# Second layer norm of the per-tile feed-forward chain divided between VectorE and GpSimd

A Trainium2 kernel in raw Bass, reviewed for correctness before it was run.

## The reference

~~~python
import numpy as np
import jax
import jax.numpy as jnp
def _softmax(x, axis=-1):
    return jax.nn.softmax(x, axis=axis)
def _gelu(x):
    return jax.nn.gelu(x, approximate=True)
def _silu(x):
    return jax.nn.silu(x)
def _sigmoid(x):
    return jax.nn.sigmoid(x)
def _layernorm(x, axis=-1, eps=1e-05):
    m = jnp.mean(x, axis=axis, keepdims=True)
    v = jnp.var(x, axis=axis, keepdims=True)
    return (x - m) / jnp.sqrt(v + eps)
def _scatter_add(tgt, idx, src, axis=0):
    return tgt.at[idx].add(src)
def _segment_sum(src, seg, n):
    return jax.ops.segment_sum(src, seg, n)
kernel_name = 'mk_seq_postln_d1_jaxref_r8_f908d2'
def setup_inputs(seed: int=0):
    np.random.seed(seed)
    _w = jnp.asarray
    def _L0_attn_setup():
        import jax, jax.numpy as jnp
        import numpy as np
        B, S, H, N, D = (2, 256, 128, 16, 64)
        PAD = -30000.0
        key = jax.random.key(seed)
        kx, kqkv, kout, krpe = jax.random.split(key, 4)
        x = jax.random.normal(kx, (B, S, H), jnp.float32)
        qkv = jax.random.normal(kqkv, (H, 3, N, D), jnp.float32) * H ** (-0.5)
        out_w = jax.random.normal(kout, (N, D, H), jnp.float32) * (N * D) ** (-0.5)
        rpe_bias = jax.random.normal(krpe, (N, S), jnp.float32) * 0.02
        return {'x': x, 'qkv': qkv, 'out_w': out_w, 'rpe_bias': rpe_bias}
    _L0_attn_in = _L0_attn_setup()
    def _L0_ffn_setup():
        import jax, jax.numpy as jnp
        import numpy as np
        DIM = 128
        def _reference_tuple_inner(x, W_r, W_k, W_v, mu_r, mu_k):
            B, T, C = x.shape
            x_prev = jnp.concatenate([jnp.zeros((B, 1, C), x.dtype), x[:, :-1, :]], axis=1)
            xr = mu_r * x + (1.0 - mu_r) * x_prev
            xk = mu_k * x + (1.0 - mu_k) * x_prev
            r = jax.nn.sigmoid(jnp.einsum('btc,dc->btd', xr, W_r))
            k = jnp.einsum('btc,dc->btd', xk, W_k)
            k_act = jnp.square(jax.nn.relu(k))
            out = r * jnp.einsum('btc,dc->btd', k_act, W_v)
            new_state = x[:, -1, :]
            return (out, new_state)
        key = jax.random.key(seed)
        ks = jax.random.split(key, 6)
        B, T, C = (8, 256, DIM)
        x = jax.random.normal(ks[0], (B, T, C), dtype=jnp.float32)
        s = 1.0 / np.sqrt(C)
        W_r = jax.random.uniform(ks[1], (C, C), jnp.float32, -s, s)
        W_k = jax.random.uniform(ks[2], (C, C), jnp.float32, -s, s)
        W_v = jax.random.uniform(ks[3], (C, C), jnp.float32, -s, s)
        mu_r = jax.random.uniform(ks[4], (C,), jnp.float32)
        mu_k = jax.random.uniform(ks[5], (C,), jnp.float32)
        return {'x': x, 'W_r': W_r, 'W_k': W_k, 'W_v': W_v, 'mu_r': mu_r, 'mu_k': mu_k}
    _L0_ffn_in = _L0_ffn_setup()
    _d = {'L0_attn_x': _L0_attn_in['x'], 'L0_attn_qkv': _L0_attn_in['qkv'], 'L0_attn_out_w': _L0_attn_in['out_w'], 'L0_attn_rpe_bias': _L0_attn_in['rpe_bias'], 'L0_ffn_W_r': _L0_ffn_in['W_r'], 'L0_ffn_W_k': _L0_ffn_in['W_k'], 'L0_ffn_W_v': _L0_ffn_in['W_v'], 'L0_ffn_mu_r': _L0_ffn_in['mu_r'], 'L0_ffn_mu_k': _L0_ffn_in['mu_k']}
    _x0 = _d['L0_attn_x']
    _d['L0_attn_x'] = jax.random.normal(jax.random.fold_in(jax.random.key(seed), 1), (4, 1024, 128), dtype=_x0.dtype)
    del _x0
    return _d
def reference(L0_attn_x, L0_attn_qkv, L0_attn_out_w, L0_attn_rpe_bias, L0_ffn_W_r, L0_ffn_W_k, L0_ffn_W_v, L0_ffn_mu_r, L0_ffn_mu_k):
    def _L0_attn_ref(x, qkv, out_w, rpe_bias):
        import jax, jax.numpy as jnp
        import numpy as np
        B, S, H, N, D = (2, 256, 128, 16, 64)
        PAD = -30000.0
        q, k, v = jnp.einsum('bsx,xMnd->Mbnsd', x, qkv)
        s = x.shape[1]
        a = jnp.einsum('bnsd,bntd->bnst', q, k) * q.shape[-1] ** (-0.5)
        cum = jnp.cumsum(rpe_bias[:, :s], axis=-1)
        rel = jnp.arange(s)[:, None] - jnp.arange(s)[None, :]
        bias = jnp.where(rel >= 0, cum[:, jnp.clip(rel, 0)], PAD)
        a = jax.nn.softmax(a + bias, axis=-1)
        mix = jnp.einsum('bnst,bntd->bnsd', a, v)
        return jnp.einsum('bnsd,ndx->bsx', mix, out_w)
    def _L0_ffn_ref(x, W_r, W_k, W_v, mu_r, mu_k):
        import jax, jax.numpy as jnp
        import numpy as np
        DIM = 128
        def _reference_tuple_inner(x, W_r, W_k, W_v, mu_r, mu_k):
            B, T, C = x.shape
            x_prev = jnp.concatenate([jnp.zeros((B, 1, C), x.dtype), x[:, :-1, :]], axis=1)
            xr = mu_r * x + (1.0 - mu_r) * x_prev
            xk = mu_k * x + (1.0 - mu_k) * x_prev
            r = jax.nn.sigmoid(jnp.einsum('btc,dc->btd', xr, W_r))
            k = jnp.einsum('btc,dc->btd', xk, W_k)
            k_act = jnp.square(jax.nn.relu(k))
            out = r * jnp.einsum('btc,dc->btd', k_act, W_v)
            new_state = x[:, -1, :]
            return (out, new_state)
        return _reference_tuple_inner(x, W_r, W_k, W_v, mu_r, mu_k)[0]
    x = L0_attn_x
    x = _layernorm(x + _L0_attn_ref(x, L0_attn_qkv, L0_attn_out_w, L0_attn_rpe_bias), axis=-1)
    x = _layernorm(x + _L0_ffn_ref(x, L0_ffn_W_r, L0_ffn_W_k, L0_ffn_W_v, L0_ffn_mu_r, L0_ffn_mu_k), axis=-1)
    return x
_drawn_inputs = setup_inputs
def setup_inputs(seed=0):
    import zlib
    import numpy as np
    out = dict(_drawn_inputs(seed))
    spreads = {}
    factors = {'L0_attn_rpe_bias': 6.542, 'L0_ffn_W_r': 3.161, 'L0_ffn_mu_r': 6.247}
    for name, (base, spread) in spreads.items():
        noise = np.random.default_rng([zlib.crc32(name.encode()), seed]).standard_normal(out[name].shape)
        drawn = base * np.exp(spread * noise) if base else spread * noise
        out[name] = jnp.asarray(drawn.astype(out[name].dtype))
    for name, factor in factors.items():
        out[name] = (out[name] * factor).astype(out[name].dtype)
    return out
~~~

## The kernel before

This version passed the check below.

Parts that the change does not touch are left out, as marked.

~~~python
import concourse.bass as bass
from concourse import mybir
from contextlib import ExitStack
F32 = mybir.dt.float32
F32R = mybir.dt.float32r
ALU = mybir.AluOpType
ACT = mybir.ActivationFunctionType
BATCH, SEQ, C = 4, 1024, 128
HEADS, D, SPAN = 16, 64, 256
P = 128
PAIRS = HEADS // 2
PAIR_STEPS = BATCH * PAIRS
TILES = SEQ // P
GROUP = 4
NEAR = SPAN + P
FAR = SEQ - NEAR
BANK = 512
SHORTEST = 256
MASKED = 30000.0
EPS = 1e-5
SCALE = -(D ** -0.5)
ROWS = [(h, i) for g in range(TILES // GROUP) for h in range(2) for i in range(GROUP * g, GROUP * g + GROUP)]
NROWS = len(ROWS)
LEAD = 4
PSLOTS = 8
def bank_list():
    out = []
    for r, (_, i) in enumerate(ROWS):
        for b0 in range(0, i + 1, 4):
            out.append((r, b0, min(4, i + 1 - b0)))
    return out
def score_at(r):
    if r < NROWS // 2:
        return BANK * (r % 4)
    width = P * (ROWS[r][1] + 1)
    return SEQ * (r % 2) + ((SEQ - width) // 2 if width - BANK < SHORTEST else 0)
def score_end(r):
    return score_at(r) + P * (ROWS[r][1] + 1 if ROWS[r][1] >= GROUP else GROUP)
def rows_since(r):
    return next(k for k in range(1, NROWS)
                if score_at((r - k) % NROWS) < score_end(r) and score_at(r) < score_end((r - k) % NROWS))
BANKS = bank_list()
NBANKS = len(BANKS)
EVACUATOR = "010110010100010101110111"
def evacuated(engine, k):
    return sum(int(c) == engine for c in EVACUATOR[:k + 1])
EVACUATED = [evacuated(engine, NBANKS) for engine in range(2)]
PROJ_SLOTS = (2, 3, 5, 7, 10, 15)
NPROJ = len(PROJ_SLOTS)
OUT_PROJ, LN1_RSTD, LN1 = 0, 1, 2
X1_T, SHIFT = 4, 4
X1_BANK = 4
LATE_SLOT = 8
RK_PROJ, GATE = 9, 11
V_PROJ, LN2_RSTD, LN2 = 12, 15, 15
TILE_MATMULS = (OUT_PROJ, RK_PROJ, V_PROJ)
WIDE = 4
MIX_FAR = (2, 5)
MIX_NEAR = 11
TILE_LAG = PAIRS + 1
CH = 13
INV_READY = (4, 13)
INV_BANK = (5, 21)
def build(nc, x, qkv, out_w, rpe, w_r, w_k, w_v, mu_r, mu_k, out):
    seq_d = nc.dram_tensor("bias_by_distance", (HEADS, 4 * P), F32, kind="Internal").ap()
    toeplitz = bass.AP(seq_d.tensor, 0, [[4 * P, HEADS], [1, P], [1, NEAR]])
    mix_d = nc.dram_tensor("mix_transposed", (PAIR_STEPS, P, SEQ), F32, kind="Internal").ap()
    inv_d = nc.dram_tensor("inverse_sums", (2, 2, 2 * GROUP, P), F32, kind="Internal").ap()
    xt_d = nc.dram_tensor("x_transposed", (BATCH, P, SEQ), F32, kind="Internal").ap()
    x_tiles = x.rearrange("b (t p) c -> p (b t) c", p=P)
    x_rows = x.rearrange("b s c -> (b s) c")
    out_rows = out.rearrange("b s c -> (b s) c")
    qkv_pairs = qkv.rearrange("c m (r h) d -> r c m (h d)", h=2)
    wo_pairs = out_w.rearrange("(r h) d c -> (h d) r c", h=2)
    with ExitStack() as ctx:
        def sb(name, shape, dt=F32):
            return ctx.enter_context(nc.sbuf_tensor(name, shape, dt))
        def ps(name, shape):
            return ctx.enter_context(nc.psum_tensor(name, shape, F32))
        def sem(name):
            return ctx.enter_context(nc.semaphore(name))
        ident = sb("ident", [P, P])
        wo = sb("wo", [P, PAIRS, C])
        w_t = sb("w_t", [P, 3, C])
        mu = sb("mu", [P, 4])
        eps = sb("eps", [P, 1])
        one = sb("one", [P, 1])
        x_cur = sb("x_cur", [P, SEQ])
        w_cur = [sb(f"w_cur{a}", [P, 3, P]) for a in range(2)]
        q_hi, q_lo, k_hi, k_lo = (sb(n, [P, SEQ], F32R) for n in ("q_hi", "q_lo", "k_hi", "k_lo"))
        v_pair = [sb(f"v_pair{a}", [P, TILES, P]) for a in range(2)]
        stacks = [sb(f"stacks{a}", [P, 6, SEQ], F32R) for a in range(2)]
        table = [sb(f"table{a}", [P, 2, SEQ]) for a in range(2)]
        prob = sb("prob", [P, PSLOTS, SEQ])
# ... lines 95 to 103 left out
        y1 = sb("y1", [P, C])
        o_tile = sb("o_tile", [P, C])
        x1 = sb("x1", [P, C])
        x1_t = sb("x1_t", [P, 1 + SEQ])
        shift = sb("shift", [P, 2, P])
        xr_t = sb("xr_t", [P, P])
        xk_t = sb("xk_t", [P, P])
        gate1, k_act, y2 = xr_t, xk_t, y1
        y3, gate = shift[:, 0, :], shift[:, 1, :]
        stats = sb("stats", [P, 2, 6])
        mv = sb("mv", [P, 2, 2])
        lnv = sb("lnv", [P, 2])
        rstd = sb("rstd", [P, 2])
        mix_last = [stacks[0][:, k, :].bitcast(F32) for k in range(6)] + [table[0][:, 0, :]]
        x_last = x_cur[:, :].rearrange("p (t c) -> p t c", c=C)
        y1_l, x1_l, shr_l, shk_l, xr_l, xk_l, gate_l, k_l = (prob[:, k, :] for k in range(8))
        y3_l, o_l = shr_l, shk_l
        stats_l = sb("stats_last", [P, 2, TILES, 6])
        mv_l = sb("mv_last", [P, 2, TILES, 2])
        lnv_l = sb("lnv_last", [P, 2, TILES])
# ... lines 124 to 203 left out
        def _(sp):
            sp.dma_start(rpe_in, rpe).then_inc(s_in_rpe, 16)
            sp.dma_start(x_in[:, 0:TILES, :], x_tiles[:, 0:TILES, :]).then_inc(s_in_x[0], 16)
            sp.dma_start(w_cur[0][:, :, :], qkv_pairs[0, :, :, :]).then_inc(s_w[0], 16)
            sp.dma_start(x_in[:, TILES:, :], x_tiles[:, TILES:, :]).then_inc(s_in_x[1], 16)
            def stack_q(n, h, done, cols=slice(0, SEQ)):
                own, dst = slice(D * h, D * h + D), q_st(h, n)
# ... lines 211 to 234 left out
            stack_k(0, 0, s_stack[0], second)
            sp.wait_ge(s_xt, BATCH - 1)
            for b in range(1, BATCH):
                sp.dma_start(xt_d[b, :, :], x_t[b - 1]).then_inc(s_xt_dram, 16)
# ... lines 239 to 241 left out
            def load_x_transposed(b):
                sp.wait_ge(s_proj, NPROJ * PAIRS * b)
                if b == 1:
                    sp.wait_ge(s_xt_dram, 16 * (BATCH - 1))
                sp.dma_start(x_cur[:, :], xt_d[b, :, :]).then_inc(s_x, 16)
            def store_mix(n, g):
# ... lines 248 to 260 left out
            def tile_loads(e):
                sp.wait_ge(s_chain, CH * e + 1)
                sp.dma_start(x_res[:, :], x_rows[e * P:e * P + P, :]).then_inc(s_xres, 16)
                for g in range(2):
                    sp.wait_ge(s_mix_d[g], 16 * PAIRS * (e // TILES + 1) + 16)
                tiles = mix_d.rearrange("(b r) d (t s) -> b t d r s", r=PAIRS, s=P)
                sp.dma_start(mix_tile[:, :, :], tiles[e // TILES, e % TILES, :, :, :]).then_inc(s_mixt, 16)
            def tile_store(e):
                sp.wait_ge(s_chain, CH * e + 2 * CH)
                sp.dma_start(out_rows[e * P:e * P + P, :], o_tile[:, :]).then_inc(s_store, 16)
            def load_mix_last(first, end):
                for g in range(2):
                    sp.wait_ge(s_mix_d[g], 16 * (PAIR_STEPS - PAIRS + end) + 16)
                for k in range(first, end):
                    sp.dma_start(mix_last[k], mix_d[PAIR_STEPS - PAIRS + k, :, :]).then_inc(last["mix_loaded"], 16)
            def step(n, prev, tile_too, more):
                if more and n > 0:
                    sp.wait_ge(s_biased, NROWS * n + 2)
                if more:
                    load_table(n + 1)
                if n + 2 < PAIR_STEPS:
                    load_weights(n + 2)
                if prev:
# ... lines 284 to 290 left out
                else:
                    sp.wait_ge(s_x, 16 * BATCH)
                    sp.wait_ge(s_proj, NPROJ * PAIR_STEPS)
                    sp.dma_start(x_last, x_tiles[:, TILES * (BATCH - 1):, :]).then_inc(last["x_loaded"], 16)
                    sp.wait_ge(s_biased, NROWS * n + 2)
                    load_mix_last(0, PAIRS - 2)
# ... lines 297 to 300 left out
                if more:
                    sp.wait_ge(s_lo, 4 * n + 8)
                    for h in range(2):
                        stack_k(n + 1, h, s_stack[h])
                if n + 1 >= TILE_LAG:
                    tile_loads(n + 1 - TILE_LAG)
                if not more:
                    load_mix_last(PAIRS - 2, PAIRS - 1)
                store_mix(n, 0) if more else None
                store_inverse(n, 1)
                if (n + 2) % PAIRS == 0 and n + 2 < PAIR_STEPS:
                    load_x_transposed((n + 2) // PAIRS)
                if tile_too:
                    tile_store(n - TILE_LAG)
            drive(step)
            spread_inverse(PAIR_STEPS - 1, 1)
            tile_store(PAIR_STEPS - TILE_LAG)
            for w in range(TILES // WIDE):
                sp.wait_ge(last["out"], w + 1)
                sp.dma_start(out.rearrange("b (t p) c -> b p t c", p=P)[BATCH - 1, :, WIDE * w:WIDE * (w + 1), :],
                             o_l[:, WIDE * P * w:WIDE * P * (w + 1)].rearrange("p (t c) -> p t c", c=C))\
                    .then_inc(last["stored"], 16)
            sp.wait_ge(last["stored"], 16 * TILES // WIDE)
            sp.wait_ge(s_store, 16 * (BATCH - 1) * TILES + 16)
        @block.gpsimd
        def _(pool):
            pool.memset(ident[:, :], 0.0).then_inc(s_const, 1)
            pool.wait_ge(s_const, 1)
            pool.affine_select(out=ident[:, :], in_=ident[:, :], compare_op=ALU.not_equal, fill=1.0, base=0,
                               pattern=[[-1, P]], channel_multiplier=1).then_inc(s_const, 1)
            pool.memset(above, 1.0).then_inc(s_const, 1)
            pool.wait_ge(s_const, 3)
            pool.affine_select(out=above, in_=above, compare_op=ALU.is_gt, fill=0.0, base=0,
                               pattern=[[P, 2], [-1, SPAN]], channel_multiplier=1).then_inc(s_const, 1)
            for a in range(2):
                pool.memset(table[a][:, :, NEAR:], 0.0).then_inc(s_zero, 1)
            pool.memset(x1_t[:, 0:1], 0.0).then_inc(s_zero, 1)
            pool.memset(eps[:, :], EPS).then_inc(s_zero, 1)
            pool.memset(one[:, :], 1.0).then_inc(s_zero, 1)
            for w in range(TILES // WIDE):
                cols = columns(w)
                pool.wait_ge(last["relu_k"], w + 1)
                nc.gpsimd.tensor_tensor(k_l[:, cols], k_l[:, cols], k_l[:, cols], ALU.mult)\
                    .then_inc(last["k_squared"], 1)
        @block.scalar
        def _(act):
            nc.scalar.preload_act_table_set("natural_log_exp_and_others")
            for a, w in enumerate((w_r, w_k, w_v)):
                act.dma_start(w_raw[:, a, :], w).then_inc(s_in_w, 16)
            act.dma_start(w_cur[1][:, :, :], qkv_pairs[1, :, :, :]).then_inc(s_w[1], 16)
            for a, m in enumerate((mu_r, mu_k)):
                act.dma_start(mu[:, a:a + 1], m.rearrange("(c a) -> c a", a=1)).then_inc(s_in_mu, 16)
            act.dma_start(wo[:, :, :], wo_pairs).then_inc(s_in_w, 16)
            def copy_x(b):
                act.wait_ge(s_setup_t, b + 2)
                nc.scalar.activation(x_t[b - 1], ps_s[0], ACT.Copy).then_inc(s_xt, 1)
            def project(m, c):
                if c == 0 and m > 0:
                    if m == 1:
                        act.wait_ge(s_first, 96)
                    for h in range(2):
                        act.wait_ge(s_stack[h], 96 * m)
                act.wait_ge(s_proj, NPROJ * m + c + 1)
                if c < 4:
                    which, at = chunk_of(m, c)
                    dst, scale = ((q_hi, SCALE), (k_hi, 1.0))[which]
                    half = slice(512 * at, 512 * at + 512)
                    nc.scalar.activation(dst[:, half], proj_bank(m, c), ACT.Copy, scale=scale).then_inc(s_hi, 1)
                else:
                    half = slice(4 * (c - 4), 4 * (c - 4) + 4)
                    if c == 4 and m >= 2:
                        act.wait_ge(s_pv, 2 * m)
                    nc.scalar.activation(v_pair[m % 2][:, half, :],
                                         proj_bank(m, c).rearrange("p (t d) -> p t d", d=P), ACT.Copy).then_inc(s_v, 1)
            def exps(n, r):
                width = P * (ROWS[r][1] + 1)
                act.wait_ge(s_biased, NROWS * n + r + 3)
                if n > 0 and r % (2 * GROUP) == 0:
                    act.wait_ge(s_inv, 2 * n - 1 + r // (2 * GROUP))
# ... lines 380 to 382 left out
            def evacuate(n, k, tile_too):
# ... lines 384 to 387 left out
                if n == 0 and r == 3 * GROUP:
                    act.wait_ge(s_xt_dram, 16 * (BATCH - 1))
                act.wait_ge(s_tr, NBANKS * (n + 1) + k + 1)
                if k == X1_BANK and tile_too:
                    at = 1 + (n - TILE_LAG) % TILES * P
                    nc.scalar.activation(x1_t[:, at:at + P], ps_t[k % 2][:, P:2 * P], ACT.Copy).then_inc(s_x1t, 1)
                if k == INV_BANK[1]:
# ... lines 395 to 397 left out
                nc.scalar.activation(pt[h][g][:, b0:b0 + nb, P * (i % GROUP):P * (i % GROUP) + P],
                                     ps_t[k % 2][:, 0:nb * P].rearrange("p (b s) -> p b s", s=P),
                                     ACT.Copy).then_inc(s_ev[1], 1)
            def tile_step(n, slot):
                e = n - TILE_LAG
                for which, at in ((0, LN1_RSTD), (1, LN2_RSTD)):
                    if slot == at:
                        act.wait_ge(s_chain, CH * (e + 1) + (3 if which == 0 else 12))
                        nc.scalar.activation(lnv[:, which:which + 1], mv[:, which, 1:2], ACT.Ln,
                                             bias=eps[:, 0:1]).then_inc(s_ln, 1)
                        act.wait_ge(s_ln, 2 * e + which + 1)
                        nc.scalar.activation(rstd[:, which:which + 1], lnv[:, which:which + 1], ACT.Exp,
                                             scale=-0.5).then_inc(s_rstd, 1)
                if slot == RK_PROJ:
                    act.wait_ge(s_e6, e + 1)
                    nc.scalar.activation(gate, ps_m[:, 0:P], ACT.Exp, scale=-1.0)
                    nc.scalar.activation(k_act[:, :], ps_m[:, P:2 * P], ACT.Relu).then_inc(s_sig, 1)
            act.wait_ge(s_setup_t, 2)
            nc.scalar.activation(x_cur[:, SEQ // 2:], ps_s[0][:, SEQ // 2:], ACT.Copy).then_inc(s_x, 16)
# ... lines 417 to 442 left out
            def ln_rstd(which, w):
                tiles = slice(WIDE * w, WIDE * (w + 1))
                act.wait_ge(last[f"mv{which + 1}"], w + 1)
                nc.scalar.activation(lnv_l[:, which, tiles], mv_l[:, which, tiles, 1], ACT.Ln, bias=eps[:, 0:1])\
                    .then_inc(last[f"ln{which + 1}"], 1)
                act.wait_ge(last[f"ln{which + 1}"], w + 1)
                nc.scalar.activation(rstd_l[:, which, tiles], lnv_l[:, which, tiles], ACT.Exp, scale=-0.5)\
                    .then_inc(last[f"rstd{which + 1}"], 1)
            def copy_x1(w):
                cols = columns(w)
                act.wait_ge(s_chain, CH * ((BATCH - 1) * TILES) + 6)
                act.wait_ge(last["x1_transposed"], w + 1)
                nc.scalar.activation(x1_t[:, 1 + cols.start:1 + cols.stop], ps_s[1][:, cols], ACT.Copy)\
                    .then_inc(last["x1_t"], 1)
            def relu_and_gate(w):
                cols = columns(w)
                act.wait_ge(last["rk_projected"], w + 1)
                nc.scalar.activation(k_l[:, cols], ps_t[w][:, :], ACT.Relu).then_inc(last["relu_k"], 1)
                nc.scalar.activation(gate_l[:, cols], ps_s[0][:, cols], ACT.Abs).then_inc(last["gate"], 1)
                act.wait_ge(last["gate"], 4 * w + 1)
                nc.scalar.activation(gate_l[:, cols], gate_l[:, cols], ACT.Exp, scale=-1.0).then_inc(last["gate"], 1)
                act.wait_ge(last["gate"], 4 * w + 2)
                nc.scalar.activation(gate_l[:, cols], gate_l[:, cols], ACT.Ln, bias=one[:, 0:1])\
                    .then_inc(last["gate"], 1)
                act.wait_ge(last["log_gate"], w + 1)
                nc.scalar.activation(gate_l[:, cols], gate_l[:, cols], ACT.Exp).then_inc(last["gate"], 1)
            tile_step(PAIR_STEPS, LN1_RSTD)
            ln_rstd(0, 0)
            act.wait_ge(s_e4, 1)
            at = 1 + (TILES - 1) * P
            nc.scalar.activation(x1_t[:, at:at + P], ps_m[:, 0:P], ACT.Copy).then_inc(s_x1t, 1)
            copy_x1(0)
            ln_rstd(0, 1)
# ... lines 476 to 483 left out
        def _(dve):
# ... lines 485 to 508 left out
            def bias(n, r):
# ... lines 510 to 516 left out
                nc.vector.tensor_tensor_reduce(prob[:, r % PSLOTS, 0:width],
                                               ps_rows[:, score_at(r):score_at(r) + width],
                                               table[n % 2][:, h, 0:width][:, ::-1], 1.0, 3.0e38, ALU.add, ALU.min,
                                               low[:, r:r + 1]).then_inc(s_biased, 1)
            def invert(n, g):
# ... lines 522 to 526 left out
            def evacuate(n, k):
# ... lines 528 to 531 left out
                if n == 0 and r == 3 * GROUP:
                    dve.wait_ge(s_xt_dram, 16 * (BATCH - 1))
                dve.wait_ge(s_tr, NBANKS * (n + 1) + k + 1)
                if k == INV_BANK[0]:
# ... lines 536 to 540 left out
            def store_mix(n, g):
                dve.wait_ge(s_pv, 2 * n + g + 3)
                dve.wait_ge(s_mix_d[g], 16 * n + 16)
                dve.wait_ge(s_inv_all[g], 32 * n + 32)
                nc.vector.tensor_tensor(mix_sb[g][:, :], ps_o[:, :], inv_all[g][:, :], ALU.mult).then_inc(s_o, 1)
            def tile_step(n, slot):
                e = n - TILE_LAG
                def link(ins, k):
                    ins.then_inc(s_chain, 1)
                    dve.wait_ge(s_chain, CH * (e + 1) + k)
                if slot == OUT_PROJ:
                    dve.wait_ge(s_e1, e + 1)
                    dve.wait_ge(s_xres, 16 * e + 16)
                    link(nc.vector.tensor_tensor(y1[:, :], ps_m[:, 0:C], x_res[:, :], ALU.add), 1)
                    link(nc.vector.bn_stats(stats[:, 0, :], y1[:, :]), 2)
                    nc.vector.bn_aggr(mv[:, 0, :], stats[:, 0, :]).then_inc(s_chain, 1)
                if slot == LN1:
                    dve.wait_ge(s_rstd, 2 * e + 1)
                    nc.vector.tensor_scalar(x1[:, :], y1[:, :], mv[:, 0, 0:1], rstd[:, 0:1],
                                            ALU.subtract, ALU.mult).then_inc(s_chain, 1)
                if slot == SHIFT:
                    dve.wait_ge(s_x1t, e + 1)
                    at = e % TILES * P
                    for a in range(2):
                        ins = nc.vector.tensor_scalar(shift[:, a, :], x1_t[:, at:at + P], mu[:, 2 + a:3 + a], None,
                                                      ALU.mult)
                    link(ins, 5)
                    for a, dst in enumerate((xr_t, xk_t)):
                        ins = nc.vector.scalar_tensor_tensor(out=dst[:, :], in0=x1_t[:, 1 + at:1 + at + P], scalar=mu[:, a:a + 1],
                                                             in1=shift[:, a, :], op0=ALU.mult, op1=ALU.add)
                    ins.then_inc(s_chain, 1)
                if slot == RK_PROJ:
                    dve.wait_ge(s_sig, e + 1)
                    nc.vector.tensor_tensor(k_act[:, :], k_act[:, :], k_act[:, :], ALU.mult)
                    nc.vector.tensor_scalar(gate1[:, :], gate, 1.0, None, ALU.add).then_inc(s_chain, 1)
                if slot == GATE:
                    dve.wait_ge(s_chain, CH * (e + 1) + 7)
                    nc.vector.reciprocal(gate, gate1[:, :]).then_inc(s_chain, 1)
                if slot == V_PROJ:
                    dve.wait_ge(s_e8, e + 1)
                    dve.wait_ge(s_chain, CH * (e + 1) + 8)
                    link(nc.vector.tensor_tensor(y2[:, :], ps_m[:, 0:C], gate, ALU.mult), 9)
                    link(nc.vector.tensor_tensor(y3, y2[:, :], x1[:, :], ALU.add), 10)
                    link(nc.vector.bn_stats(stats[:, 1, :], y3), 11)
                    nc.vector.bn_aggr(mv[:, 1, :], stats[:, 1, :]).then_inc(s_chain, 1)
                if slot == LN2:
                    dve.wait_ge(s_rstd, 2 * e + 2)
                    dve.wait_ge(s_store, 16 * e + 16)
                    nc.vector.tensor_scalar(o_tile[:, :], y3, mv[:, 1, 0:1], rstd[:, 1:2],
                                            ALU.subtract, ALU.mult).then_inc(s_chain, 1)
            for c in range(4):
                project(0, c)
            for r in range(LEAD):
                bias(0, r)
            dve.wait_ge(s_wt, 1)
            nc.vector.tensor_copy(w_t[:, :, :], ps_t[0][:, 0:3 * P].rearrange("p (a n) -> p a n", a=3)).then_inc(s_wt, 1)
            dve.wait_ge(s_in_mu, 32)
            nc.vector.tensor_scalar(mu[:, 2:4], mu[:, 0:2], -1.0, 1.0, ALU.mult, ALU.add).then_inc(s_mu, 1)
            def empty_banks(n, slot):
                for k in range(NBANKS):
                    if BANKS[k][0] == slot and EVACUATOR[k] == "0":
                        evacuate(n, k)
            def step(n, prev, tile_too, more):
                for slot in range(NROWS):
                    if slot == LATE_SLOT:
                        empty_banks(n, slot)
                    for row in rows_ahead(n, more, slot):
                        bias(*row)
                    if tile_too and slot == GATE:
                        tile_step(n, slot)
                    if slot in INV_READY:
                        invert(n, INV_READY.index(slot))
                    if more and slot in PROJ_SLOTS[:4]:
                        project(n + 1, PROJ_SLOTS.index(slot))
                    if slot != LATE_SLOT:
                        empty_banks(n, slot)
                    if prev and slot == MIX_FAR[1] + 1:
                        store_mix(n - 1, 1)
                    if slot == MIX_NEAR + 1:
                        store_mix(n, 0)
                    if tile_too and slot != GATE:
                        tile_step(n, slot)
            drive(step)
            def add_residual(w):
                cols = columns(w)
                dve.wait_ge(s_tr, NBANKS * (PAIR_STEPS + 1))
                dve.wait_ge(last["x_loaded"], 16)
                dve.wait_ge(last["out_projected"], w + 1)
                nc.vector.tensor_tensor(y1_l[:, cols], ps_s[0][:, cols], x_cur[:, cols], ALU.add)\
                    .then_inc(last["part1"], 1)
            def each(w):
                return range(WIDE * w, WIDE * (w + 1))
            def norm_stats(which, w, y):
# ... lines 634 to 637 left out
                for t in each(w):
                    ins = nc.vector.bn_aggr(mv_l[:, which, t, :], stats_l[:, which, t, :])
                ins.then_inc(last[f"mv{which + 1}"], 1)
            def normed(which, w, y, dst, done):
                dve.wait_ge(last[f"rstd{which + 1}"], w + 1)
                for t in each(w):
                    ins = nc.vector.tensor_scalar(dst[:, P * t:P * t + P], y[:, P * t:P * t + P],
                                                  mv_l[:, which, t, 0:1], rstd_l[:, which, t:t + 1],
                                                  ALU.subtract, ALU.mult)
                ins.then_inc(done, 1)
            def add_last_pair(w):
                cols = columns(w)
                dve.wait_ge(last["pair_projected"], w + 1)
                dve.wait_ge(last["part1"], w + 1)
                nc.vector.tensor_tensor(y1_l[:, cols], ps_s[1][:, cols], y1_l[:, cols], ALU.add)\
                    .then_inc(last["y1"], 1)
                dve.wait_ge(last["y1"], w + 1)
                norm_stats(0, w, y1_l)
            def shift_tokens(w):
                cols = columns(w)
                dve.wait_ge(last["x1_t"], w + 1)
                for a, dst in enumerate((shr_l, shk_l)):
                    ins = nc.vector.tensor_scalar(dst[:, cols], x1_t[:, cols], mu[:, 2 + a:3 + a], None, ALU.mult)
                ins.then_inc(last["shifted"], 1)
                dve.wait_ge(last["shifted"], w + 1)
                for a, (dst, shifted) in enumerate(((xr_l, shr_l), (xk_l, shk_l))):
                    ins = nc.vector.scalar_tensor_tensor(out=dst[:, cols], in0=x1_t[:, 1 + cols.start:1 + cols.stop],
                                                         scalar=mu[:, a:a + 1], in1=shifted[:, cols],
                                                         op0=ALU.mult, op1=ALU.add)
                ins.then_inc(last["xrk"], 1)
            def log_gate(w):
                cols = columns(w)
                dve.wait_ge(last["gate"], 4 * w + 3)
                nc.vector.scalar_tensor_tensor(out=gate_l[:, cols], in0=ps_s[0][:, cols], scalar=0.0,
                                               in1=gate_l[:, cols], op0=ALU.min, op1=ALU.subtract)\
                    .then_inc(last["log_gate"], 1)
            def gated_sum(w):
                cols = columns(w)
                dve.wait_ge(last["v_projected"], w + 1)
                dve.wait_ge(last["gate"], 4 * w + 4)
                nc.vector.tensor_tensor(y1_l[:, cols], ps_s[1][:, cols], gate_l[:, cols], ALU.mult)\
                    .then_inc(last["y2"], 1)
                dve.wait_ge(last["y2"], w + 1)
                nc.vector.tensor_tensor(y3_l[:, cols], y1_l[:, cols], x1_l[:, cols], ALU.add)\
                    .then_inc(last["y3"], 1)
                dve.wait_ge(last["y3"], w + 1)
                norm_stats(1, w, y3_l)
            for slot in sorted({OUT_PROJ, LN1}):
                tile_step(PAIR_STEPS, slot)
            add_residual(0)
            add_last_pair(0)
            normed(0, 0, y1_l, x1_l, last["x1"])
            store_mix(PAIR_STEPS - 1, 1)
            tile_step(PAIR_STEPS, SHIFT)
            shift_tokens(0)
            add_residual(1)
            add_last_pair(1)
            normed(0, 1, y1_l, x1_l, last["x1"])
            for slot in sorted({RK_PROJ, GATE}):
                tile_step(PAIR_STEPS, slot)
            shift_tokens(1)
            log_gate(0)
            tile_step(PAIR_STEPS, V_PROJ)
            gated_sum(0)
            tile_step(PAIR_STEPS, LN2)
            log_gate(1)
            normed(1, 0, y3_l, o_l, last["out"])
            gated_sum(1)
            normed(1, 1, y3_l, o_l, last["out"])
        @block.tensor
        def _(pe):
            pe.wait_ge(s_const, 2)
            pe.wait_ge(s_in_rpe, 16)
            for a in range(2):
                ins = nc.tensor.transpose(ps_t[0][:, HEADS * a:HEADS * a + HEADS],
                                          pt[0][0][0:HEADS, 0, P * a:P * a + P], ident[0:HEADS, 0:HEADS])
            ins.then_inc(s_rpe_t, 1)
            def transpose_x(b, first=0, end=TILES):
                pe.wait_ge(s_in_x[min(b, 1)], 16)
                if b == 1:
                    pe.wait_ge(s_x_first, 1)
                    pe.wait_ge(s_x, 16)
                if b > 1:
                    pe.wait_ge(s_xt, b - 1)
                for t in range(first, end):
                    ins = nc.tensor.transpose(ps_s[0][:, P * t:P * t + P], x_in[:, TILES * b + t, :], ident[:, :])
                ins.then_inc(s_setup_t, 1)
            transpose_x(0, 0, GROUP)
            transpose_x(0, GROUP, TILES)
            pe.wait_ge(s_rpe_t, 2)
            pe.wait_ge(s_const, 4)
            for a in range(2):
                ins = nc.tensor.matmul(ps_t[1][0:HEADS, 0:SPAN], rpe_t[:, a, :], above[:, a, :],
                                       start=(a == 0), stop=(a == 1))
            ins.then_inc(s_seq_mm, 1)
            def wait_chunk(m, c):
                if 0 <= c < 4:
                    pe.wait_ge(s_lo, 4 * m + c + 1)
                else:
                    pe.wait_ge(s_v, 2 * m + (c - 3 if c > 0 else 0))
            def wait_tile(e, matmuls):
                if matmuls in (0, 1):
                    pe.wait_ge(s_chain, CH * (e + matmuls) + (9 if matmuls == 0 else 1))
                elif matmuls == 2:
                    pe.wait_ge(s_sig, e + 1)
                else:
                    pe.wait_ge(s_chain, CH * (e + 1) + 9)
            def project(m, c, tile_too):
                if c == 0:
# ... lines 747 to 787 left out
            def transpose(n, r, tile_too):
                pe.wait_ge(s_exp, NROWS * n + r + 1)
                for k in (k for k in range(NBANKS) if BANKS[k][0] == r):
# ... lines 791 to 802 left out
                    if k == X1_BANK and tile_too:
                        pe.wait_ge(s_chain, CH * (n - TILE_LAG + 1) + 4)
                        ins = nc.tensor.transpose(ps_t[k % 2][:, P:2 * P], x1[:, :], ident[:, :])
                    ins.then_inc(s_tr, 1)
            def mix(n, g, first, end):
# ... lines 808 to 814 left out
                for j in range(first, end):
# ... lines 816 to 819 left out
                    if j == final:
                        ins.then_inc(s_pv, 1)
            def tile_step(n, slot, more=False):
                e = n - TILE_LAG
                if more and slot in TILE_MATMULS:
                    wait_chunk(n + 1, sum(at <= slot for at in PROJ_SLOTS) - 1)
                if n == PAIR_STEPS - 1 and slot == OUT_PROJ:
                    pe.wait_ge(s_v, 2 * PAIR_STEPS)
                if slot in TILE_MATMULS:
                    wait_tile(e, TILE_MATMULS.index(slot))
# ... lines 830 to 835 left out
                if slot == RK_PROJ:
                    pe.wait_ge(s_chain, CH * (e + 1) + 6)
                    nc.tensor.matmul(ps_m[:, 0:P], xr_t[:, :], w_t[:, 0, :], start=True, stop=True)
                    nc.tensor.matmul(ps_m[:, P:2 * P], w_t[:, 1, :], xk_t[:, :], start=True, stop=True)\
                        .then_inc(s_e6, 1)
                if slot == V_PROJ:
                    pe.wait_ge(s_chain, CH * (e + 1) + 7)
                    nc.tensor.matmul(ps_m[:, 0:C], k_act[:, :], w_t[:, 2, :], start=True, stop=True).then_inc(s_e8, 1)
            pe.sem_inc(s_tr, NBANKS)
            pe.sem_inc(s_pv, 2)
# ... lines 846 to 851 left out
            transpose_x(3)
            pe.wait_ge(s_xt, BATCH - 1)
            pe.wait_ge(s_lo, 4)
            for r in range(LEAD):
# ... lines 856 to 884 left out
            def project_last_pair(w):
                pe.wait_ge(s_o, 2 * (PAIR_STEPS - 1) + w + 2)
                for t in range(WIDE):
                    ins = nc.tensor.matmul(ps_s[1][:, P * (WIDE * w + t):P * (WIDE * w + t) + P],
                                           mix_sb[w][:, P * t:P * t + P], wo[:, PAIRS - 1, :], start=True, stop=True)
                ins.then_inc(last["pair_projected"], 1)
            def transpose_x1(w):
                pe.wait_ge(last["x1"], w + 1)
                for t in range(WIDE * w, WIDE * (w + 1)):
                    ins = nc.tensor.transpose(ps_s[1][:, P * t:P * t + P], x1_l[:, P * t:P * t + P], ident[:, :])
                ins.then_inc(last["x1_transposed"], 1)
            def project_rk(w):
                if w == 0:
                    for which in range(2):
                        pe.wait_ge(s_ev[which], EVACUATED[which] * (PAIR_STEPS + 1))
                pe.wait_ge(last["xrk"], w + 1)
                for t in range(WIDE * w, WIDE * (w + 1)):
# ... lines 902 to 912 left out
            pe.wait_ge(last["mix_loaded"], 16 * (PAIRS - 1))
            pe.wait_ge(s_biased, NROWS * PAIR_STEPS + 2)
            out_project(0)
            project_last_pair(0)
            mix(PAIR_STEPS - 1, 1, 0, TILES)
            wait_tile((BATCH - 1) * TILES - 1, 1)
            pe.wait_ge(s_chain, CH * (BATCH - 1) * TILES + 4)
            nc.tensor.transpose(ps_m[:, 0:P], x1[:, :], ident[:, :]).then_inc(s_e4, 1)
            transpose_x1(0)
            out_project(1)
            project_last_pair(1)
            pe.wait_ge(s_x1t, (BATCH - 1) * TILES)
            tile_step(PAIR_STEPS, RK_PROJ)
            project_rk(0)
# ... lines 927 to 931 left out
_INS = ['L0_attn_x', 'L0_attn_qkv', 'L0_attn_out_w', 'L0_attn_rpe_bias', 'L0_ffn_W_r', 'L0_ffn_W_k', 'L0_ffn_W_v',
        'L0_ffn_mu_r', 'L0_ffn_mu_k']
def kernel(**inputs):
# ... lines 935 to 940 left out
    for name in _INS:
        a = _np.ascontiguousarray(inputs[name])
        arrays[f"in_{name}"] = a
        args.append(nc.dram_tensor(f"in_{name}", a.shape, _mybir.dt.from_np(a.dtype), kind="ExternalInput").ap())
    shape = inputs['L0_attn_x'].shape
    args.append(nc.dram_tensor("out_y", shape, _mybir.dt.float32, kind="ExternalOutput").ap())
# ... lines 947 to 950 left out
~~~

## The change

The change takes two elementwise operations per token tile off VectorE, which also adds biases and empties PSUM. GpSimd, idle after set-up until it squares the last batch's `k_l`, now forms the residual sum `y3 = y2 + x1` and the normalized `o_tile`, while VectorE keeps `bn_stats` and `bn_aggr` in a new `LN2_STATS` slot. Both engines hand work over through the existing `s_chain` semaphore, which still counts 13 links per tile. GpSimd runs all 24 pipelined tiles before squaring the last batch's `k_l`.

~~~diff
--- before.py
+++ after.py
@@ -51,9 +51,9 @@
 X1_T, SHIFT = 4, 4
 X1_BANK = 4
 LATE_SLOT = 8
 RK_PROJ, GATE = 9, 11
-V_PROJ, LN2_RSTD, LN2 = 12, 15, 15
+V_PROJ, LN2_STATS, LN2_RSTD = 12, 13, 15
 TILE_MATMULS = (OUT_PROJ, RK_PROJ, V_PROJ)
 WIDE = 4
 MIX_FAR = (2, 5)
 MIX_NEAR = 11
@@ -336,8 +336,16 @@
                 pool.memset(table[a][:, :, NEAR:], 0.0).then_inc(s_zero, 1)
             pool.memset(x1_t[:, 0:1], 0.0).then_inc(s_zero, 1)
             pool.memset(eps[:, :], EPS).then_inc(s_zero, 1)
             pool.memset(one[:, :], 1.0).then_inc(s_zero, 1)
+            for e in range((BATCH - 1) * TILES):
+                pool.wait_ge(s_chain, CH * (e + 1) + 9)
+                nc.gpsimd.tensor_tensor(y3, y2[:, :], x1[:, :], ALU.add).then_inc(s_chain, 1)
+                pool.wait_ge(s_chain, CH * (e + 1) + 12)
+                pool.wait_ge(s_rstd, 2 * e + 2)
+                pool.wait_ge(s_store, 16 * e + 16)
+                nc.gpsimd.tensor_scalar(o_tile[:, :], y3, mv[:, 1, 0:1], rstd[:, 1:2],
+                                        ALU.subtract, ALU.mult).then_inc(s_chain, 1)
             for w in range(TILES // WIDE):
                 cols = columns(w)
                 pool.wait_ge(last["relu_k"], w + 1)
                 nc.gpsimd.tensor_tensor(k_l[:, cols], k_l[:, cols], k_l[:, cols], ALU.mult)\
@@ -578,17 +586,13 @@
                     nc.vector.reciprocal(gate, gate1[:, :]).then_inc(s_chain, 1)
                 if slot == V_PROJ:
                     dve.wait_ge(s_e8, e + 1)
                     dve.wait_ge(s_chain, CH * (e + 1) + 8)
-                    link(nc.vector.tensor_tensor(y2[:, :], ps_m[:, 0:C], gate, ALU.mult), 9)
-                    link(nc.vector.tensor_tensor(y3, y2[:, :], x1[:, :], ALU.add), 10)
+                    nc.vector.tensor_tensor(y2[:, :], ps_m[:, 0:C], gate, ALU.mult).then_inc(s_chain, 1)
+                if slot == LN2_STATS:
+                    dve.wait_ge(s_chain, CH * (e + 1) + 10)
                     link(nc.vector.bn_stats(stats[:, 1, :], y3), 11)
                     nc.vector.bn_aggr(mv[:, 1, :], stats[:, 1, :]).then_inc(s_chain, 1)
-                if slot == LN2:
-                    dve.wait_ge(s_rstd, 2 * e + 2)
-                    dve.wait_ge(s_store, 16 * e + 16)
-                    nc.vector.tensor_scalar(o_tile[:, :], y3, mv[:, 1, 0:1], rstd[:, 1:2],
-                                            ALU.subtract, ALU.mult).then_inc(s_chain, 1)
             for c in range(4):
                 project(0, c)
             for r in range(LEAD):
                 bias(0, r)
@@ -698,9 +702,9 @@
             shift_tokens(1)
             log_gate(0)
             tile_step(PAIR_STEPS, V_PROJ)
             gated_sum(0)
-            tile_step(PAIR_STEPS, LN2)
+            tile_step(PAIR_STEPS, LN2_STATS)
             log_gate(1)
             normed(1, 0, y3_l, o_l, last["out"])
             gated_sum(1)
             normed(1, 1, y3_l, o_l, last["out"])
~~~

## The check

The check is the build for the chip, then a run in the instruction-level simulator with its race detector on. The run must end, and the outputs must be finite and agree with the reference within bounds. The ways it can end:

A. it passes
B. a data race: two accesses to the same memory (SBUF, PSUM or DRAM) that nothing orders, a PSUM bank conflict among them
C. a semaphore race: a wait that different increments can meet, or an increment or clear that is not ordered with a wait and can change what the wait sees
D. deadlock or hang: instructions wait on each other for ever, whether the build finds the cycle, the simulator stops, or the run times out
E. NaN or inf turns up in an output or on the way
F. wrong values: finite, but they differ from the reference by more than the check allows
G. a read of memory that was never written or still holds another tile's data, or an access out of bounds
H. the build refuses the kernel: no space, an operand or instruction that the hardware rules do not allow, or a check of the builder such as low-precision accumulation
I. the chip stops the program with an error

## The review, before the run

**Count of `s_chain`.** Each tile still gives `CH = 13` increments. VectorE gives 1 to 9, 11 and 12, and GpSimd gives 10 and 13. With the initial offset of 13, link k of tile e is the value 13(e+1)+k. Inside one tile every handover is ordered: GpSimd waits for +9, VectorE for +10, GpSimd for +12. The loop covers e = 0..23, matching `n - TILE_LAG` up to 22 plus the tail call.

**Boundary between tiles (least trusted).** `tile_store(e)` waits for `CH * e + 2 * CH`, which should mean link 13 of tile e. All links used to come from VectorE, so program order put link 13 before link 1 of the next tile. Now link 13 is GpSimd's `o_tile` write, and link 1 of tile e+1 is VectorE's `y1` add.

The places that could order these two increments are:
- VectorE no longer waits for `s_rstd` 2e+2 after `LN2_STATS`, and it does not wait for link 13 before the next `y1` add.
- The `y1` add waits for `s_e1` and `s_xres`. PE's `wait_tile(e+1, 0)` asks only for 13(e+1)+9, which is link 9 of tile e.
- SP issues `tile_loads(e+1)` in step n, before `tile_store(e)`, so neither `x_res` nor `mix_tile` carries the order.
- The wait inside `link` comes after the increment it belongs to.

For e = 0, bn_aggr brings the count to 25. SP waits for 26. Either GpSimd's `o_tile` or VectorE's `y1` of tile 1 can supply that increment. If VectorE is first, the DMA reads `o_tile` before it is written. Even when GpSimd is first in simulated time, nothing guarantees it. This is a wait that two unordered increments can meet, from the first tile boundary onward.

**Tail.** GpSimd's program order puts every `k_squared` operation after tile 23. Its last trip waits for 13·24+12, which needs `tile_step(PAIR_STEPS, LN2_STATS)`. VectorE issues that after `gated_sum(0)`, which waits for `last["v_projected"]`. The V projection consumes the squared `k_l`, so its left-out PE code must wait for `last["k_squared"]`, which only GpSimd increments. GpSimd waits on VectorE, VectorE on PE, and PE on GpSimd. That is a second fault, a deadlock, but it is reached only after all the pipelined steps. A race detector that reports as the run proceeds meets the `s_chain` ambiguity far earlier.

**Buffers checked.**
- `y2` aliases `y1`. VectorE passes the +10 wait before writing the next `y1`, so GpSimd's read is finished. Safe.
- `x1` is rewritten at `LN1` of the next tile, also after the +10 wait. Safe.
- `y3` aliases `shift[:, 0, :]`. VectorE rewrites it at `SHIFT`, after the link-1 wait for 13(e+2)+1, which needs both link 13 and link 1. Safe.
- `mv[:, 1]` and `rstd[:, 1]` are rewritten only late in the next tile, behind that same wait. Safe.
- `o_tile` reuse: GpSimd waits for `s_store` at 16e+16, so the previous store has finished. Only the read after the write is unprotected.
- GpSimd's write of `y3` and its later read are separated by the +12 wait, so the Q7 cores are ordered.

**Operands and numerics.** GpSimd touches only SBUF here. The PSUM operand stays in VectorE's `y2` multiply. The Trainium skill's "GPSIMD Engine Reference" forbids PSUM access, and that rule is respected. Shapes are `[128,128]` with `[128,1]` fp32 scalars, and the arithmetic is unchanged.

**Chances.** A 3%, B 6%, C 54%, D 32%, E 0%, F 1%, G 2%, H 2%, I 0%.

Forecast: C

## The result

The version failed with a semaphore race.

~~~text
SemaphoreRace: DVE (I-5953) increments semaphore 154:tile_chain from 26 to 27 and is not ordered after SP (I-450)'s wait for it >= 26, which can be met by Pool (I-1424) (incremented it to 26) and also by this update: on hardware the wait may pass after either.
~~~

## The repair

A later version passed the same check. Against the failing version:

~~~diff
--- before.py
+++ after.py
@@ -331,31 +331,36 @@
             pool.memset(above, 1.0).then_inc(s_const, 1)
             pool.wait_ge(s_const, 3)
             pool.affine_select(out=above, in_=above, compare_op=ALU.is_gt, fill=0.0, base=0,
                                pattern=[[P, 2], [-1, SPAN]], channel_multiplier=1).then_inc(s_const, 1)
             for a in range(2):
                 pool.memset(table[a][:, :, NEAR:], 0.0).then_inc(s_zero, 1)
             pool.memset(x1_t[:, 0:1], 0.0).then_inc(s_zero, 1)
             pool.memset(eps[:, :], EPS).then_inc(s_zero, 1)
             pool.memset(one[:, :], 1.0).then_inc(s_zero, 1)
-            for e in range((BATCH - 1) * TILES):
+            def finish_tile(e):
                 pool.wait_ge(s_chain, CH * (e + 1) + 9)
                 nc.gpsimd.tensor_tensor(y3, y2[:, :], x1[:, :], ALU.add).then_inc(s_chain, 1)
                 pool.wait_ge(s_chain, CH * (e + 1) + 12)
                 pool.wait_ge(s_rstd, 2 * e + 2)
                 pool.wait_ge(s_store, 16 * e + 16)
                 nc.gpsimd.tensor_scalar(o_tile[:, :], y3, mv[:, 1, 0:1], rstd[:, 1:2],
                                         ALU.subtract, ALU.mult).then_inc(s_chain, 1)
-            for w in range(TILES // WIDE):
+            def square(w):
                 cols = columns(w)
                 pool.wait_ge(last["relu_k"], w + 1)
                 nc.gpsimd.tensor_tensor(k_l[:, cols], k_l[:, cols], k_l[:, cols], ALU.mult)\
                     .then_inc(last["k_squared"], 1)
+            for e in range((BATCH - 1) * TILES - 1):
+                finish_tile(e)
+            square(0)
+            finish_tile((BATCH - 1) * TILES - 1)
+            square(1)
         @block.scalar
         def _(act):
             nc.scalar.preload_act_table_set("natural_log_exp_and_others")
             for a, w in enumerate((w_r, w_k, w_v)):
                 act.dma_start(w_raw[:, a, :], w).then_inc(s_in_w, 16)
             act.dma_start(w_cur[1][:, :, :], qkv_pairs[1, :, :, :]).then_inc(s_w[1], 16)
             for a, m in enumerate((mu_r, mu_k)):
                 act.dma_start(mu[:, a:a + 1], m.rearrange("(c a) -> c a", a=1)).then_inc(s_in_mu, 16)
             act.dma_start(wo[:, :, :], wo_pairs).then_inc(s_in_w, 16)
@@ -553,18 +558,19 @@
                 nc.vector.tensor_tensor(mix_sb[g][:, :], ps_o[:, :], inv_all[g][:, :], ALU.mult).then_inc(s_o, 1)
             def tile_step(n, slot):
                 e = n - TILE_LAG
                 def link(ins, k):
                     ins.then_inc(s_chain, 1)
                     dve.wait_ge(s_chain, CH * (e + 1) + k)
                 if slot == OUT_PROJ:
                     dve.wait_ge(s_e1, e + 1)
                     dve.wait_ge(s_xres, 16 * e + 16)
+                    dve.wait_ge(s_chain, CH * (e + 1))
                     link(nc.vector.tensor_tensor(y1[:, :], ps_m[:, 0:C], x_res[:, :], ALU.add), 1)
                     link(nc.vector.bn_stats(stats[:, 0, :], y1[:, :]), 2)
                     nc.vector.bn_aggr(mv[:, 0, :], stats[:, 0, :]).then_inc(s_chain, 1)
                 if slot == LN1:
                     dve.wait_ge(s_rstd, 2 * e + 1)
                     nc.vector.tensor_scalar(x1[:, :], y1[:, :], mv[:, 0, 0:1], rstd[:, 0:1],
                                             ALU.subtract, ALU.mult).then_inc(s_chain, 1)
                 if slot == SHIFT:
                     dve.wait_ge(s_x1t, e + 1)
~~~

## Which parts matter

Each of these was run through the same check:

- only the part of the repair at lines 340 to 340 (from `for e in range((BATCH - 1) * TILES):`) of the failing version: deadlocked ("DeadlockException: Deadlock detected! / simulate(): machine quiescent with 30 timeline(s) still parked — deadlock: /   core 0 I-11351: parked on DeviceAcquire { device: Engine { engine: PE, component: WAIT_STAGE }, role: OTHER, parts: DeviceParts { mask: 65535, mode: 0 } }")
- only the part of the repair at lines 348 to 348 (from `for w in range(TILES // WIDE):`) of the failing version: failed with a semaphore race, as before
- only the part of the repair at lines 562 to 562 (from `link(nc.vector.tensor_tensor(y1[:, :], ps_m[:, 0:C], x_res[:, :], ALU.`) of the failing version: deadlocked ("DeadlockException: Deadlock detected! / simulate(): machine quiescent with 51 timeline(s) still parked — deadlock: /   core 0 I-1397: parked on SemWait { wait: SyncWait { sync_type: semaphore, id: 154, ant_name: Some("tile_chain"), wait_mode: sem_ge_imm, wait_value: Some(325), wait_reg: None }, receive_overhead_ns: 0 }")
- the repair without its part at lines 353 to 353 (from `@block.scalar`) of the failing version: deadlocked ("DeadlockException: Deadlock detected! / simulate(): machine quiescent with 28 timeline(s) still parked — deadlock: /   core 0 I-11371: parked on DeviceAcquire { device: Engine { engine: PE, component: WAIT_STAGE }, role: OTHER, parts: DeviceParts { mask: 65535, mode: 0 } }")
- the repair without its part at lines 562 to 562 (from `link(nc.vector.tensor_tensor(y1[:, :], ps_m[:, 0:C], x_res[:, :], ALU.`) of the failing version: failed with a semaphore race, as before

## Why

**The fault.** The change splits `s_chain`, which VectorE alone used to count link by link, between two engines. Link 13 of a tile is now GpSimd's `o_tile` write:

`nc.gpsimd.tensor_scalar(o_tile[:, :], y3, mv[:, 1, 0:1], rstd[:, 1:2], ALU.subtract, ALU.mult).then_inc(s_chain, 1)`

Link 1 of the next tile is still VectorE's `y1` add, `link(nc.vector.tensor_tensor(y1[:, :], ps_m[:, 0:C], x_res[:, :], ALU.add), 1)`. While VectorE did both, its program order put link 13 first. In the failing version nothing does.

**The arithmetic.** Link k of tile e brings the count to 13(e+1)+k. For e = 0, VectorE's `bn_aggr` (link 12) makes it 25. `tile_store(0)` on SP waits for `CH * e + 2 * CH` = 26. Two increments can now take 25 to 26: GpSimd's `o_tile` of tile 0, or VectorE's `y1` of tile 1.

VectorE reaches that add after `s_e1` and `s_xres`. PE's `wait_tile(e, 0)` asks for 13e+9, which for tile 1 is 22. In SP's step, `tile_loads(n + 1 - TILE_LAG)` comes before `tile_store(n - TILE_LAG)`. None of the printed waits carries link 13. The wait inside `link` follows its own increment.

In the run Pool came first (to 26) and DVE second, "from 26 to 27". The tool objects that DVE's update could equally have met the wait for 26. The same boundary recurs after every pipelined tile except the last, e = 23, which has no successor.

**What removes it.** The one line `dve.wait_ge(s_chain, CH * (e + 1))` before the `y1` add. It asks for 13 at e = 0, the starting value, and for 26 at e = 1. With 25 on the count, only GpSimd can now supply 26, so 26 again means that `o_tile` is written. This orders the two engines for real and does not merely silence the check. The repair without this line failed with the same semaphore race, so this repair needs the line.

**A second fault behind it.** With that line alone, the kernel deadlocked, with a wait for 325 on `tile_chain`. The only printed wait for 325 is `tile_store(23)`: 13·23 + 26. In code order:
- GpSimd, in its last trip (e = 23), stands before 13·24+12 = 324. The `k_squared` operations come after the loop.
- VectorE raises 324 in `tile_step(PAIR_STEPS, LN2_STATS)`, which follows `gated_sum(0)`. That waits for `last["v_projected"]`.
- PE's last V projection is among the lines left out. That it waits for `last["k_squared"]` is inferred.

So GpSimd would wait for VectorE, VectorE for PE, and PE for GpSimd. SP's wait for 325 is a consequence. The repair puts `square(0)` before `finish_tile((BATCH - 1) * TILES - 1)`. The wait-only version and the full repair differ in just this reordering, so the reordering cures the hang. It has nothing to do with the reported race.

**What the other runs show.** The part at 340 alone turns the tile loop into a function that nothing calls, and the repair without the calls at 353 never runs either function. Both drop needed GpSimd work, so their deadlocks say nothing about the original order. The part at 348 alone still met the race.

**Not settled.** Whether VectorE would ever win on hardware is not shown. Nor is it shown whether `square(1)` could also stand before the last `finish_tile` (not run).

## On a chip

It can do harm on a chip: if VectorE's `y1` increment lands first, SP can start the store while `o_tile` still holds old data, and wrong rows can then reach `out`, with nothing in the program to report it; which engine would win there is not shown. This rests on the counts in the code and on the Trainium skill's "Trainium Architecture — The Big Picture", which says that the engines run in parallel and synchronize only through semaphores. The tail deadlock, seen in the run with the wait alone, would by the same waits hang the chip as well.

## The review in hindsight

The review named the fault and the right letter. The deciding step was "For e = 0, bn_aggr brings the count to 25. SP waits for 26. Either GpSimd's `o_tile` or VectorE's `y1` of tile 1 can supply that increment." It got there by listing what could order the two increments, and by noticing that "The wait inside `link` comes after the increment it belongs to." The tool's message bears out both numbers.

It also found the deadlock in the tail and judged correctly that the run would meet the race first. The run with the added wait alone confirms that a deadlock lies behind the race. One step is stated more firmly than the printed code allows: "its left-out PE code must wait for `last["k_squared"]`" is an inference, and the runs confirm only that moving `square(0)` forward removes the hang.

## What to carry to other kernels

When work moves to another engine but keeps incrementing the same counting semaphore, recheck every wait on that semaphore, above all where one trip's last increment meets the next trip's first. A threshold means a particular event only if the other increments cannot bring the count to it before that event has happened; a wait placed after an increment does not order that increment. Also place the moved work in the new engine's program order against whatever already stood there: a fixed loop put in front of older work can close a cycle that an earlier failure hides.
